# A change to a kernel

A Trainium2 kernel in raw Bass. Each change is traced through the code before it is run; then its result is given, and at the end why.

## The inputs

From the reference program:

~~~python
kernel_name = 'mk_adj_resnorm_d2_adj_r2_c0cbb4'
_drawn_inputs = setup_inputs
def setup_inputs(seed: int=0):
    np.random.seed(seed)
    _w = jnp.asarray
    def _rec_inputs():
        import jax
        import jax.numpy as jnp
        _gk = jax.random.key(seed)
        x = -0.006082 + 1.001 * jax.random.normal(jax.random.fold_in(_gk, 1), (64, 128, 64), jnp.float32)
        _a = jax.random.bernoulli(jax.random.fold_in(_gk, 2), 0.125, (64, 128, 128))
        _a = jnp.logical_or(_a, jnp.swapaxes(_a, -1, -2))
        _a = jnp.logical_or(_a, jnp.eye(128, dtype=bool))
        _af = _a.astype(jnp.float32)
        _af = _af * jax.random.uniform(jax.random.fold_in(_gk, 3), (64, 128, 128), jnp.float32, 0.05, 4.42607)
        adj = _af
        return (x, adj)
    x, adj = _rec_inputs()
    def _L0_gnn_setup():
        import jax, jax.numpy as jnp
        import numpy as np
        key = jax.random.key(seed)
        ks = jax.random.split(key, 6)
        B, N, F, H, O = (2, 256, 64, 192, 64)
        x = jax.random.normal(ks[0], (B, N, F), dtype=jnp.float32)
        adj = jax.random.normal(ks[1], (B, N, N), dtype=jnp.float32)
        W1 = jax.random.normal(ks[2], (2 * F, H), dtype=jnp.float32) * (1.0 / np.sqrt(2 * F))
        b1 = jax.random.normal(ks[3], (H,), dtype=jnp.float32) * 0.02
        W2 = jax.random.normal(ks[4], (H, O), dtype=jnp.float32) * (1.0 / np.sqrt(H))
        b2 = jax.random.normal(ks[5], (O,), dtype=jnp.float32) * 0.02
        return {'x': x, 'adj': adj, 'W1': W1, 'b1': b1, 'W2': W2, 'b2': b2}
    _L0_gnn_all = _L0_gnn_setup()
    _L0_gnn_in = {k: v for k, v in _L0_gnn_all.items() if k in ('W1', 'b1', 'W2', 'b2')}
    del _L0_gnn_all
    def _L1_gnn_setup():
        import jax, jax.numpy as jnp
        import numpy as np
        B, L, C, OUT = (32, 512, 64, 64)
        BN_EPS = 1e-05
        key = jax.random.key(seed)
        kH, kA, kW = jax.random.split(key, 3)
        H = jax.random.normal(kH, (B, L, C), dtype=jnp.float32)
        A = jax.random.uniform(kA, (B, L, L), dtype=jnp.float32)
        gamma = jnp.ones((C,), jnp.float32)
        beta = jnp.zeros((C,), jnp.float32)
        W = jax.random.normal(kW, (C, OUT), dtype=jnp.float32) * 0.05
        b = jnp.zeros((OUT,), jnp.float32)
        return {'H': H, 'A': A, 'gamma': gamma, 'beta': beta, 'W': W, 'b': b}
    _L1_gnn_all = _L1_gnn_setup()
    _L1_gnn_in = {k: v for k, v in _L1_gnn_all.items() if k in ('gamma', 'beta', 'W', 'b')}
    del _L1_gnn_all
    return {'x': x, 'adj': adj, 'L0_gnn_W1': _L0_gnn_in['W1'], 'L0_gnn_b1': _L0_gnn_in['b1'], 'L0_gnn_W2': _L0_gnn_in['W2'], 'L0_gnn_b2': _L0_gnn_in['b2'], 'L1_gnn_gamma': _L1_gnn_in['gamma'], 'L1_gnn_beta': _L1_gnn_in['beta'], 'L1_gnn_W': _L1_gnn_in['W'], 'L1_gnn_b': _L1_gnn_in['b']}
def setup_inputs(seed=0):
    import zlib
    import numpy as np
    out = dict(_drawn_inputs(seed))
    spreads = {'L1_gnn_gamma': (1.0, 0.2), 'L1_gnn_beta': (0.0, 0.1), 'L1_gnn_b': (0.0, 0.1)}
    factors = {'L0_gnn_b1': 6.339, 'L0_gnn_b2': 8.0}
    for name, (base, spread) in spreads.items():
        noise = np.random.default_rng([zlib.crc32(name.encode()), seed]).standard_normal(out[name].shape)
        drawn = base * np.exp(spread * noise) if base else spread * noise
        out[name] = jnp.asarray(drawn.astype(out[name].dtype))
    for name, factor in factors.items():
        out[name] = (out[name] * factor).astype(out[name].dtype)
    return out
~~~

## The kernel

This version passes the check below. Parts that the changes do not touch are left out, as marked.

~~~python
import concourse.bass as bass
from concourse import mybir
from contextlib import ExitStack
def gnn_kernel(nc, x, adj, W1, b1, W2, b2, gamma, beta, W, bvec, out):
    f32, bf16 = mybir.dt.float32, mybir.dt.bfloat16
    ALU, ACT, AX = mybir.AluOpType, mybir.ActivationFunctionType, mybir.AxisListType
    NB, N, F = x.shape
    H = W1.shape[1]
    EPS = 1e-5
    HU = 4
    UNITS = H // HU
    SETS = 8
    C1, HQ = 3, 2
    HH = H // 2
    HALF_UNITS = UNITS // 2
    PARTS = 3
    PROWS, QROWS = PARTS, PARTS * HU
    QP0 = PROWS * SETS
    BANKS = 4
    LAG = 4
    RING = 4
    BIG = float(2 ** 60)
    PAIRS = NB // 2
    EU = UNITS // 2
    WLOADS, QSTORES = SETS, C1
    assert UNITS == SETS * C1 * HQ and N == 128 and 2 * F == 128
    ctx = ExitStack()
    with ctx:
        def sb(name, shape, dt=f32):
            return ctx.enter_context(nc.sbuf_tensor(name, shape, dt))
        def sem(name):
            return ctx.enter_context(nc.semaphore(name))
        GB = 8
        GROUPS = NB // GB
        wq = [sb(f"wq{i}", [128, C1, SETS, HQ, N]) for i in range(2)]
        mv = [sb(f"mv{i}", [128, HU, C1, HQ, N]) for i in range(2)]
        tparts = [sb(f"tparts{i}", [HH, PARTS, 2, HQ, N]) for i in range(2)]
        at_all = sb("at_all", [128, NB, N])
        x_all = sb("x_all", [128, NB, F])
        x1t_all = sb("x1t_all", [128, PAIRS, N])
# ... lines 41 to 52 left out
        d_all = sb("d_all", [128, NB])
# ... lines 54 to 59 left out
        half_up = sb("half_up", [128, NB])
        half_down = sb("half_down", [128, NB])
        ident = sb("ident", [128, 128])
# ... lines 63 to 65 left out
        ones = sb("ones", [1, 128])
# ... lines 67 to 79 left out
        lw = sb("lw", [128, F])
        lb_row = sb("lb_row", [1, F])
# ... lines 82 to 84 left out
        bn_st = sb("bn_st", [128, 8, 6])
        bn_mv = sb("bn_mv", [128, 2])
        bn = sb("bn", [128, 8])
        w_bn = sb("w_bn", [128, 2, F])
        shift = sb("shift", [F, N])
        e_all = sb("e_all", [128, F])
        rs_all = sb("rs_all", [128, NB])
        sd_all = sb("sd_all", [128, NB])
        l1_tiles = wq[0][:, :, :, :, :].rearrange("p c s q k -> p (c s q k)").rearrange(
            "p (t b f) -> p t b f", b=GB, f=F)
        xe, ys, zz, zl, y2, yf = ([l1_tiles[:, 2 * t + i] for i in range(2)] for t in range(6))
        g_st = sb("g_st", [128, GB, 6])
        g_mv = sb("g_mv", [128, GB, 2])
        g_rstd = sb("g_rstd", [128, GB])
        d_bank = [ctx.enter_context(nc.psum_tensor(f"d_bank{i}", [128, 512], f32)) for i in range(BANKS)]
        s_bank = [ctx.enter_context(nc.psum_tensor(f"s_bank{i}", [128, 512], f32)) for i in range(2)]
        bx = ctx.enter_context(nc.psum_tensor("bx", [128, 512], f32))
        by = ctx.enter_context(nc.psum_tensor("by", [128, 512], f32))
        q_dram = [nc.dram_tensor(f"q_scratch{i}", (SETS, HU, PARTS, C1, HQ * N), f32, kind="Internal").ap()
                  for i in range(2)]
        p_dram = [nc.dram_tensor(f"p_scratch{i}", (PARTS, HH, HQ * N), f32, kind="Internal").ap()
                  for i in range(2)]
# ... lines 107 to 118 left out
        d_done, masks_made = sem("d_done"), sem("masks_made")
# ... lines 120 to 124 left out
        x1t_psum, x1t_copied = sem("x1t_psum"), sem("x1t_copied")
        t_step, q_step, pow_consts = sem("t_step"), sem("q_step"), sem("pow_consts")
        var_ready, rstd_step, rstd_ready = sem("var_ready"), sem("rstd_step"), sem("rstd_ready")
        bn_var, bn_rstd, g_var, g_rstd_ready = sem("bn_var"), sem("bn_rstd"), sem("g_var"), sem("g_rstd_ready")
        bn_ready, bn_comb, wbn_ready, e_psum = sem("bn_ready"), sem("bn_comb"), sem("wbn_ready"), sem("e_psum")
        rs_ready, xw_psum, xe_ready, ys_ready = sem("rs_ready"), sem("xw_psum"), sem("xe_ready"), sem("ys_ready")
        ay_psum, zz_ready, zl_ready = sem("ay_psum"), sem("zz_ready"), sem("zl_ready")
        zd_ready, y2_ready, mv_ready, yc_ready = sem("zd_ready"), sem("y2_ready"), sem("mv_ready"), sem("yc_ready")
        yf_ready, out_stored = sem("yf_ready"), [sem(f"out_stored{i}") for i in range(2)]
        block = ctx.enter_context(nc.Block())
        def hi(ap):
            return ap.bitcast(bf16)
        def graphs(eng, program):
            program(0, 0, True, False)
            program(1, 1, False, False)
            with eng.Fori(1, PAIRS - 1) as pair:
                program(2 * pair, 0, False, False)
                program(2 * pair + 1, 1, False, False)
            program(NB - 2, 0, False, False, True)
            program(NB - 1, 1, False, True, True)
        @block.sync
        def _(sp):
# ... lines 147 to 151 left out
            sp.dma_start(b2_row[:, :], b2.rearrange("(a h) -> a h", a=1)).then_inc(b_in, 16)
            sp.dma_start(lb_row[:, :], bvec.rearrange("(a h) -> a h", a=1)).then_inc(b_in, 16)
            for i in range(2):
                sp.dma_start(a_in[i][:, :], adj[i]).then_inc(a_loaded[i], 16)
            sp.dma_start(w2_sb[:, :, :], W2.rearrange("(t h) o -> h t o", t=2)).then_inc(w2_in, 16)
            for i in range(2):
                rows = slice(F * i, F * i + F)
                sp.dma_start(lw[rows], W).then_inc(l1_in, 16)
                sp.dma_start(gb[rows, 0:1], gamma.rearrange("(c a) -> c a", a=1)).then_inc(l1_in, 16)
                sp.dma_start(gb[rows, 1:2], beta.rearrange("(c a) -> c a", a=1)).then_inc(l1_in, 16)
            sp.dma_start(x_all[:, :, :], x.rearrange("b j f -> j b f")).then_inc(x_all_in, 16)
            def value(v):
                if isinstance(v, int):
                    return v
                reg = sp.alloc_register()
                sp.reg_mov(reg, v)
                return sp.snap(reg, donate=True)
            def counts(n):
                return {"parts": value(n + 1), "wq_before": value(16 * WLOADS * (n - 1)),
                        "mv_before": value(16 * (n - 1)), "d_before": value(EU * (n - 1)),
                        "q_stored": value(16 * QSTORES * (n + 1)), "p_stored": value(16 * (n + 1))}
# ... lines 173 to 194 left out
            operands(counts(0), 0, True)
            def graph(b, par, first, last, last_pair=False):
                ahead, done, pairs_done = value(b + 2), value(b + 1), value(b // 2 + 1)
                cnt = counts(b + 1)
                if not last_pair:
                    sp.wait_ge(at_psum, done)
                    sp.wait_ge(d_done, done)
                    sp.dma_start(a_in[par][:, :], adj[bass.ds(ahead, 1)].rearrange("a j k -> (a j) k"))\
                        .then_inc(a_loaded[par], 16)
# ... lines 204 to 209 left out
            graphs(sp, graph)
            for g in range(GROUPS):
                sp.wait_ge(yf_ready, g + 1)
                sp.dma_start(out[GB * g:GB * g + GB].rearrange("b j o -> j b o"), yf[g % 2][:, :, :])\
                    .then_inc(out_stored[g % 2], 16)
            for i in range(2):
                sp.wait_ge(out_stored[i], 16 * (GROUPS // 2))
        @block.gpsimd
        def _(pool):
            steps = [0]
            def link(ins):
                steps[0] += 1
                ins.then_inc(pool_step, 1)
                pool.wait_ge(pool_step, steps[0])
            nc.gpsimd.memset(eps[:, :], EPS).then_inc(pow_consts, 1)
            nc.gpsimd.memset(half_up[:, :], 0.5).then_inc(pow_consts, 1)
            nc.gpsimd.memset(half_down[:, :], -0.5).then_inc(pow_consts, 1)
            link(nc.gpsimd.memset(pat_w[:, :], 0.0))
            for i in range(PROWS):
# ... lines 229 to 240 left out
            for i in range(2):
                nc.gpsimd.memset(qn[i][:, PARTS], 1.0).then_inc(qn_ones, 1)
            def split_t(n, par):
                for t in (1, 0):
                    pool.wait_ge(t_copied, 2 * n + 2 - t)
                    for i in range(1, PARTS):
                        part = tparts[par][:, i, t].rearrange("p q k -> p (q k)")
# ... lines 248 to 252 left out
            def split_q(n, par):
                pool.wait_ge(pq_copied, n + 1)
                nc.gpsimd.tensor_tensor(pn[par][:, :], pn[par][:, :], b1_all[:, :], ALU.add).then_inc(q_step, 1)
                for i in range(1, PARTS):
                    t = qn[par]
                    if i == 2:
                        pool.wait_ge(q_step, 2 * n + 2)
                    nc.gpsimd.tensor_tensor(t[:, i], t[:, i - 1], hi(t[:, i - 1])[:, 1::2], ALU.subtract)\
                        .then_inc(q_step if i == 1 else q_split, 1)
            def finish_hm(o, par, first):
                pool.wait_ge(s_copied, 2 * o + 2)
                if not first:
                    pool.wait_ge(hmt_psum, o)
                nc.gpsimd.tensor_tensor(hm[:, :, :], pn[par][:, :].rearrange("p (t h) -> p t h", t=2),
                                        sums[par][:, :, PARTS], ALU.mult).then_inc(hm_step, 1)
                for i in range(PARTS):
                    pool.wait_ge(hm_step, PARTS * o + i + 1)
                    nc.gpsimd.tensor_tensor(hm[:, :, :], hm[:, :, :], sums[par][:, :, i], ALU.subtract)\
                        .then_inc(hm_ready if i == PARTS - 1 else hm_step, 1)
            def rstd(o):
                pool.wait_ge(var_ready, o + 1)
                nc.gpsimd.tensor_tensor(ln_var[:, :], ln_mv[:, 1:2], eps[:, 0:1], ALU.add).then_inc(rstd_step, 1)
                pool.wait_ge(rstd_step, o + 1)
                nc.gpsimd.tensor_tensor(ln_rstd[:, :], ln_var[:, :], half_down[:, 0:1], ALU.pow)\
                    .then_inc(rstd_ready, 1)
            pool.wait_ge(pow_consts, 3)
            pool.wait_ge(bias_ready, 1)
            split_t(0, 0)
            split_q(0, 0)
            def graph(b, par, first, last, last_pair=False):
                if not last:
                    split_t(b + 1, 1 - par)
# ... lines 285 to 288 left out
                    split_q(b + 1, 1 - par)
                if par == 0 and not first:
                    keep_x1(b)
            def keep_x1(b):
                pool.wait_ge(x1_ready, b)
                pool_copy = nc.gpsimd.tensor_copy(x_all[:, bass.ds(b - 2, 2)], x1[:, :, :])
                pool_copy.then_inc(x1_kept, 1)
            graphs(pool, graph)
            finish_hm(NB - 1, 1, False)
            rstd(NB - 1)
            keep_x1(NB)
            pool.wait_ge(d_done, NB)
            nc.gpsimd.tensor_tensor(sd_all[:, :], d_all[:, :], half_up[:, :], ALU.pow).then_inc(rs_ready, 1)
            nc.gpsimd.tensor_tensor(rs_all[:, :], d_all[:, :], half_down[:, :], ALU.pow).then_inc(rs_ready, 1)
            pool.wait_ge(bn_var, 1)
            nc.gpsimd.tensor_tensor(bn[:, 4:5], bn[:, 3:4], half_down[:, 0:1], ALU.pow).then_inc(bn_rstd, 1)
            for g in range(GROUPS):
                i = g % 2
                b0 = GB * g
                pool.wait_ge(xe_ready, g + 1)
                if g == 0:
                    pool.wait_ge(rs_ready, 2)
                if g >= 2:
                    pool.wait_ge(ay_psum, g - 1)
                nc.gpsimd.tensor_tensor(ys[i][:, :, :], xe[i][:, :, :],
                                        rs_all[:, b0:b0 + GB].unsqueeze(2).broadcast_to([128, GB, F]), ALU.mult)\
                    .then_inc(ys_ready, 1)
                pool.wait_ge(zz_ready, g + 1)
                nc.gpsimd.tensor_tensor(zz[i][:, :, :], xe[i][:, :, :], zz[i][:, :, :], ALU.subtract)\
                    .then_inc(zd_ready, 1)
                pool.wait_ge(zl_ready, g + 1)
                if g == 0:
                    pool.wait_ge(x1_kept, PAIRS)
                if g >= 2:
                    pool.wait_ge(yc_ready, g - 1)
                nc.gpsimd.tensor_tensor(y2[i][:, :, :], zl[i][:, :, :], x_all[:, b0:b0 + GB], ALU.add)\
                    .then_inc(y2_ready, 1)
                pool.wait_ge(mv_ready, g + 1)
                nc.gpsimd.tensor_tensor(y2[i][:, :, :], y2[i][:, :, :],
                                        g_mv[:, :, 0:1].broadcast_to([128, GB, F]), ALU.subtract)\
                    .then_inc(yc_ready, 1)
                pool.wait_ge(g_var, g + 1)
                nc.gpsimd.tensor_tensor(g_rstd[:, :], g_rstd[:, :], half_down[:, 0:GB], ALU.pow)\
                    .then_inc(g_rstd_ready, 1)
        @block.scalar
        def _(act):
            act.wait_ge(pats_ready, 1)
            nc.scalar.activation(mv[0][:, :, :, :, :].rearrange("p h c q k -> p h (c q k)"),
                                 pat_m[:, :].unsqueeze(2).broadcast_to([128, HU, C1 * HQ * N]), ACT.Copy)\
# ... lines 338 to 341 left out
            def copy_xt(pair):
                act.wait_ge(xt_psum, pair + 1)
                nc.scalar.activation(xt[:, :], by[:, 0:N], ACT.Copy).then_inc(xt_copied, 1)
            def copy_t_q(n, par, first_use):
                act.wait_ge(t_psum, n + 1)
                if not first_use:
                    act.wait_ge(q_stored, 16 * QSTORES * (n - 1))
                    act.wait_ge(p_stored, 16 * (n - 1))
                nc.scalar.activation(tparts[par][:, 0, 1].rearrange("p q k -> p (q k)"),
                                     bx[0:HH, HQ * N:2 * HQ * N], ACT.Copy).then_inc(t_copied, 1)
            def copy_t_p(par):
                for q in range(HQ):
                    ins = nc.scalar.activation(tparts[par][:, 0, 0, q], bx[0:HH, N * q:N * q + N], ACT.Identity,
                                               bias=b1t_all[:, q:q + 1])
                ins.then_inc(t_copied, 1)
            def copy_at(n):
                act.wait_ge(at_psum, n + 1)
                nc.scalar.activation(at_all[:, bass.ds(n, 1)].rearrange("p a k -> p (a k)"), by[:, 0:N], ACT.Copy)\
                    .then_inc(at_copied, 1)
            def copy_pq(n, par, first_use):
                act.wait_ge(pq_psum, n + 1)
                if not first_use:
                    act.wait_ge(contracted, UNITS * (n - 1))
                    act.wait_ge(hm_ready, n - 1)
                nc.scalar.activation(pn[par][:, :], bx[:, 0:H], ACT.Copy)
                nc.scalar.activation(qn[par][:, 0], bx[:, H:2 * H], ACT.Copy).then_inc(pq_copied, 1)
            def copy_sums(b, par, half, first_use):
                act.wait_ge(contracted, UNITS * b + HALF_UNITS * (half + 1))
                if not first_use and half == 0:
                    act.wait_ge(hm_ready, b - 1)
                nc.scalar.activation(sums[par][:, half].rearrange("p i h -> p (i h)"),
                                     s_bank[half][:, 0:(PARTS + 1) * HH], ACT.Copy).then_inc(s_copied, 1)
            def copy_hmt(o, first_use):
                act.wait_ge(hmt_psum, o + 1)
                if not first_use:
                    act.wait_ge(l0_psum, o)
                nc.scalar.activation(hm_t[:, :, :].rearrange("p t k -> p (t k)"), by[0:HH, 0:2 * N], ACT.Copy)\
                    .then_inc(hmt_copied, 1)
            def copy_x1t(pair):
                act.wait_ge(x1t_psum, pair + 1)
                nc.scalar.activation(x1t_all[:, bass.ds(pair, 1)].rearrange("p a k -> p (a k)"), by[:, 0:N], ACT.Copy)\
                    .then_inc(x1t_copied, 1)
# ... lines 384 to 389 left out
            nc.scalar.preload_act_table(ACT.Sigmoid)
            def graph(b, par, first, last, last_pair=False):
                for v in range(EU):
                    act.wait_ge(d_for_act, EU * b + v + 1)
                    if not (first and v < RING):
                        act.wait_ge(contracted, UNITS * b + 2 * (v - RING) + 1)
                    nc.scalar.activation(ind_a[v % RING][:, :], d_bank[2 * v % BANKS][:, :], ACT.Sigmoid, scale=BIG)\
                        .then_inc(act_ind, 1)
# ... lines 398 to 416 left out
            copy_sums(NB - 1, 1, 1, True)
            copy_hmt(NB - 1, False)
            copy_x1t(PAIRS - 1)
        @block.vector
        def _(dve):
            steps = [0]
            def link(ins):
                steps[0] += 1
                ins.then_inc(dve_step, 1)
                dve.wait_ge(dve_step, steps[0])
            link(nc.vector.memset(ones[:, :], 1.0))
            for i in range(2):
                link(nc.vector.memset(w_nat[i][:, :, :], 0.0))
                link(nc.vector.memset(w_t[i][:, :, :, :], 0.0))
            link(nc.vector.memset(w_bn[:, :, :], 0.0))
# ... lines 432 to 437 left out
            def even_units(ap, a, b):
                return ap.rearrange("p (v k h) -> p v k h", k=2, h=HU)[:, a:b, 0]
# ... lines 440 to 443 left out
            def reorder(dst, src):
                for q in range(HQ):
                    ins = nc.vector.tensor_copy(
                        dst[:, q].rearrange("p (m c) -> p c m", c=C1),
                        src.rearrange("p (c q m) -> p c q m", c=C1, q=HQ)[:, :, q])
                return ins
# ... lines 450 to 456 left out
            dve.wait_ge(ident_ready, 1)
            nc.vector.tensor_scalar(neg_big[:, :], ident[:, :], -BIG, None, ALU.mult).then_inc(weights_ready, 1)
            dve.wait_ge(bias_psum, 1)
            link(nc.vector.tensor_copy(b1_all[:, :], by[:, 0:H]))
# ... lines 461 to 466 left out
            def degree(n, par):
                dve.wait_ge(a_loaded[par], 16 * (n // 2 + 1))
                nc.vector.tensor_reduce(d_all[:, bass.ds(n, 1)], a_in[par][:, :], AX.X, ALU.add).then_inc(d_done, 1)
            def make_masks(n, par):
                dve.wait_ge(at_copied, n + 1)
                at = at_all[:, bass.ds(n, 1)].rearrange("p a k -> p (a k)")
                nc.vector.tensor_scalar(mask[par][:, :], at, 0.0, None, ALU.is_gt)
                nc.vector.tensor_scalar(nmask[par][:, :], at, 0.0, None, ALU.is_le).then_inc(masks_made, 1)
            def norm_step(o, par, k):
                xo = x_all[:, bass.ds(o, 1)].rearrange("p a f -> p (a f)")
                if k == 0:
                    dve.wait_ge(l0_psum, o + 1)
                    if par == 0 and not (isinstance(o, int) and o == 0):
                        dve.wait_ge(x1_kept, o // 2)
                        dve.wait_ge(x1t_psum, o // 2)
                    nc.vector.tensor_tensor(x1[:, par], xo, bx[:, 0:F], ALU.add).then_inc(l0_added, 1)
                elif k == 1:
                    dve.wait_ge(l0_added, o + 1)
                    nc.vector.bn_stats(ln_stats[:, :], x1[:, par]).then_inc(ln_step, 1)
                elif k == 2:
                    nc.vector.bn_aggr(ln_mv[:, :], ln_stats[:, :]).then_inc(var_ready, 1)
                elif k == 3:
                    dve.wait_ge(rstd_ready, o + 1)
                    nc.vector.tensor_scalar(x1[:, par], x1[:, par], ln_mv[:, 0:1], ln_rstd[:, 0:1],
                                            ALU.subtract, ALU.mult).then_inc(x1_ready, 1)
# ... lines 492 to 507 left out
            dve.wait_ge(x_all_in, 16)
            def graph(b, par, first, last, last_pair=False):
                for w in range(EU):
                    if w == 16 and not first:
# ... lines 512 to 515 left out
                    nc.vector.scalar_tensor_tensor(
                        out=ind_v[w % RING][:, :].rearrange("p (h k) -> p h k", k=N),
                        in0=d_bank[(2 * w + 1) % BANKS][:, :].rearrange("p (h k) -> p h k", k=N), scalar=0.0,
                        in1=mask[par][:, :].unsqueeze(1).broadcast_to([128, HU, N]),
                        op0=ALU.is_gt, op1=ALU.mult).then_inc(dve_ind, 1)
                    if w == 2 and not last:
                        degree(b + 1, 1 - par)
                    if w in (14, 15, 16, 20) and not first:
                        norm_step(b - 1, 1 - par, min(w - 14, 3))
                    if w == 18 and not last:
                        make_masks(b + 1, 1 - par)
            graphs(dve, graph)
            for k in range(4):
                if k == 2:
                    dve.wait_ge(ln_step, NB)
                norm_step(NB - 1, 1, k)
            dve.wait_ge(x1t_copied, PAIRS)
            x1t_flat = x1t_all[:, :, :].rearrange("p a k -> p (a k)")
            for i in range(8):
                w = PAIRS * N // 8
                link(nc.vector.bn_stats(bn_st[:, i], x1t_flat[:, w * i:w * i + w]))
            nc.vector.bn_aggr(bn_mv[:, :], bn_st[:, :, :].rearrange("p a b -> p (a b)")).then_inc(bn_ready, 1)
            dve.wait_ge(bn_comb, 1)
            link(nc.vector.tensor_copy(bn[:, 0:3], bx[:, 0:3]))
            link(nc.vector.tensor_tensor(bn[:, 3:4], bn[:, 2:3], bn[:, 2:3], ALU.mult))
            nc.vector.tensor_scalar(bn[:, 3:4], bn[:, 3:4], bn[:, 1:2], EPS, ALU.add, ALU.add).then_inc(bn_var, 1)
            dve.wait_ge(bn_rstd, 1)
            dve.wait_ge(l1_in, 96)
            link(nc.vector.tensor_tensor(bn[:, 5:6], bn[:, 4:5], gb[:, 0:1], ALU.mult))
            link(nc.vector.tensor_tensor(bn[:, 6:7], bn[:, 0:1], bn[:, 5:6], ALU.mult))
            link(nc.vector.tensor_tensor(bn[:, 7:8], gb[:, 1:2], bn[:, 6:7], ALU.subtract))
            for i in range(2):
                r = slice(F * i, F * i + F)
                link(nc.vector.tensor_scalar(w_bn[r, i], lw[r], bn[r, 5:6], None, ALU.mult))
            nc.vector.tensor_copy(shift[:, :], bn[0:F, 7:8].broadcast_to([F, N])).then_inc(wbn_ready, 1)
            dve.wait_ge(e_psum, 1)
            link(nc.vector.tensor_copy(e_all[:, :], by[:, 0:F]))
            for g in range(GROUPS):
                i = g % 2
                b0 = GB * g
                dve.wait_ge(xw_psum, g + 1)
                if g >= 2:
                    dve.wait_ge(zd_ready, g - 1)
                nc.vector.tensor_tensor(xe[i][:, :, :], d_bank[i][:, :].rearrange("p (b f) -> p b f", f=F),
                                        e_all[:, :].unsqueeze(1).broadcast_to([128, GB, F]), ALU.add)\
                    .then_inc(xe_ready, 1)
                dve.wait_ge(ay_psum, g + 1)
                if g >= 2:
                    dve.wait_ge(zl_ready, g - 1)
                nc.vector.tensor_tensor(zz[i][:, :, :], d_bank[2 + i][:, :].rearrange("p (b f) -> p b f", f=F),
                                        sd_all[:, b0:b0 + GB].unsqueeze(2).broadcast_to([128, GB, F]), ALU.mult)\
                    .then_inc(zz_ready, 1)
                dve.wait_ge(zd_ready, g + 1)
                if g >= 2:
                    dve.wait_ge(y2_ready, g - 1)
                nc.vector.scalar_tensor_tensor(out=zl[i][:, :, :], in0=zz[i][:, :, :], scalar=0.01,
                                               in1=zz[i][:, :, :], op0=ALU.mult, op1=ALU.max).then_inc(zl_ready, 1)
                dve.wait_ge(y2_ready, g + 1)
                if g >= 1:
                    dve.wait_ge(yc_ready, g)
                for k in range(GB):
                    ins = nc.vector.bn_stats(g_st[:, k], y2[i][:, k])
                link(ins)
                for k in range(GB):
                    ins = nc.vector.bn_aggr(g_mv[:, k], g_st[:, k])
                ins.then_inc(mv_ready, 1)
                dve.wait_ge(mv_ready, g + 1)
                nc.vector.tensor_scalar(g_rstd[:, :], g_mv[:, :, 1], EPS, None, ALU.add).then_inc(g_var, 1)
                dve.wait_ge(g_rstd_ready, g + 1)
                dve.wait_ge(yc_ready, g + 1)
                if g >= 2:
                    dve.wait_ge(out_stored[i], 16 * (g // 2))
                nc.vector.tensor_tensor(yf[i][:, :, :], y2[i][:, :, :],
                                        g_rstd[:, :].unsqueeze(2).broadcast_to([128, GB, F]), ALU.mult)\
                    .then_inc(yf_ready, 1)
        @block.tensor
        def _(pe):
            def transpose_xt(pair):
                pe.wait_ge(x_loaded, 16 * (pair + 1))
                nc.tensor.transpose(by[:, 0:N], x_in[:, :, :].rearrange("p b f -> p (b f)"), ident[:, :])\
                    .then_inc(xt_psum, 1)
            def transpose_at(n, par):
                pe.wait_ge(a_loaded[par], 16 * (n // 2 + 1))
                nc.tensor.transpose(by[:, 0:N], a_in[par][:, :], ident[:, :]).then_inc(at_psum, 1)
            def project_t(n, par):
                for t in range(2):
                    for q in range(HQ):
                        k = (HQ * t + q) * N
                        ins = nc.tensor.matmul(bx[0:HH, k:k + N], w_t[par][:, t, q], xt[:, :], start=True, stop=True)
                ins.then_inc(t_psum, 1)
            def project_pq(n, par):
                nc.tensor.matmul(bx[:, 0:2 * H], xt[:, :], w_nat[par][:, :, :].rearrange("p t h -> p (t h)"),
                                 start=True, stop=True).then_inc(pq_psum, 1)
            def transpose_hm(o):
                pe.wait_ge(hm_ready, o + 1)
                for t in range(2):
                    ins = nc.tensor.transpose(by[0:HH, N * t:N * t + N], hm[:, t], ident[:, :])
                ins.then_inc(hmt_psum, 1)
            def layer0(o, par):
                pe.wait_ge(hmt_copied, o + 1)
                for t in range(2):
                    nc.tensor.matmul(bx[:, 0:F], hm_t[:, t], w2_sb[:, t], start=(t == 0), stop=False)
                for i in range(PARTS):
                    ins = nc.tensor.matmul(bx[:, 0:F], mask[par][:, :], hi(b2_parts[:, i])[:, 1::2],
                                           start=False, stop=(i == PARTS - 1))
                ins.then_inc(l0_psum, 1)
            def transpose_x1(pair):
                pe.wait_ge(x1_ready, 2 * pair + 2)
                nc.tensor.transpose(by[:, 0:N], x1[:, :, :].rearrange("p b f -> p (b f)"), ident[:, :])\
                    .then_inc(x1t_psum, 1)
# ... lines 626 to 729 left out
            graphs(pe, graph)
            pe.wait_ge(act_ind, EU * NB)
            pe.wait_ge(dve_ind, EU * NB)
            for u in range(UNITS - LAG, UNITS):
                contract(u, 1)
            pe.wait_ge(hmt_copied, NB - 1)
            transpose_hm(NB - 1)
            pe.wait_ge(l0_added, NB - 1)
            layer0(NB - 1, 1)
            transpose_x1(PAIRS - 1)
            pe.wait_ge(bn_ready, 1)
            nc.tensor.matmul(bx[:, 0:2], havg[:, :], bn_mv[:, :], start=True, stop=True)
            nc.tensor.matmul(bx[:, 2:3], hdif[:, :], bn_mv[:, 0:1], start=True, stop=True).then_inc(bn_comb, 1)
            pe.wait_ge(wbn_ready, 1)
            nc.tensor.matmul(by[:, 0:F], shift[:, :], lw[0:F], start=True, stop=False)
            nc.tensor.matmul(by[:, 0:F], ones[:, :], lb_row[:, :], start=False, stop=True).then_inc(e_psum, 1)
            def project_x(g):
                if g >= 2:
                    pe.wait_ge(xe_ready, g - 1)
                for k in range(GB // 2):
                    ins = nc.tensor.matmul(d_bank[g % 2][:, 2 * F * k:2 * F * k + 2 * F],
                                           x1t_all[:, GB // 2 * g + k], w_bn[:, :, :].rearrange("p a f -> p (a f)"),
                                           start=True, stop=True)
                ins.then_inc(xw_psum, 1)
            project_x(0)
            for g in range(GROUPS):
                if g + 1 < GROUPS:
                    project_x(g + 1)
                pe.wait_ge(ys_ready, g + 1)
                if g >= 2:
                    pe.wait_ge(zz_ready, g - 1)
                for k in range(GB):
                    ins = nc.tensor.matmul(d_bank[2 + g % 2][:, F * k:F * k + F], at_all[:, GB * g + k],
                                           ys[g % 2][:, k], start=True, stop=True)
                ins.then_inc(ay_psum, 1)
_INS = ["x", "adj", "L0_gnn_W1", "L0_gnn_b1", "L0_gnn_W2", "L0_gnn_b2",
        "L1_gnn_gamma", "L1_gnn_beta", "L1_gnn_W", "L1_gnn_b"]
_OUTS = [((64, 128, 64), "float32")]
def kernel(**inputs):
# ... lines 769 to 774 left out
    for name in _INS:
        a = _np.ascontiguousarray(inputs[name])
        arrays[f"in_{name}_dram"] = a
        args.append(nc.dram_tensor(f"in_{name}_dram", a.shape, _mybir.dt.from_np(a.dtype), kind="ExternalInput").ap())
    for i, (shape, dtype) in enumerate(_OUTS):
        dt = _mybir.dt.from_np(_np.dtype(dtype))
        args.append(nc.dram_tensor(f"out_{i}_dram", shape, dt, kind="ExternalOutput").ap())
# ... lines 782 to 785 left out
~~~

## The check

Each version is built for the chip and then run in the instruction-level simulator with its race detector on. The run must end, and the outputs must be finite and agree with the reference within bounds. A version can fail by a data race, a semaphore race, a deadlock, NaN or inf, wrong values, a read of memory that it has not written, or a refusal by the build. The simulator fills memory that was never written with NaN and refuses most reads of bytes that still belong to an earlier tile.

## Change 1, to the kernel above

~~~diff
--- before.py
+++ after.py
@@ -86,20 +86,26 @@
         bn_mv = sb("bn_mv", [128, 2])
         bn = sb("bn", [128, 8])
         w_bn = sb("w_bn", [128, 2, F])
-        shift = sb("shift", [F, N])
-        e_all = sb("e_all", [128, F])
+        shift = sb("shift", [F, PARTS])
+        e_parts = sb("e_parts", [PARTS, PARTS, F])
+        e_sel = sb("e_sel", [PARTS, F])
+        ones_bf = sb("ones_bf", [PARTS, N], bf16)
         rs_all = sb("rs_all", [128, NB])
         sd_all = sb("sd_all", [128, NB])
-        l1_tiles = wq[0][:, :, :, :, :].rearrange("p c s q k -> p (c s q k)").rearrange(
-            "p (t b f) -> p t b f", b=GB, f=F)
-        xe, ys, zz, zl, y2, yf = ([l1_tiles[:, 2 * t + i] for i in range(2)] for t in range(6))
-        g_st = sb("g_st", [128, GB, 6])
-        g_mv = sb("g_mv", [128, GB, 2])
-        g_rstd = sb("g_rstd", [128, GB])
+        l1_tiles = [t[:, :, :, :, :].rearrange("p c s q k -> p (c s q k)").rearrange(
+            "p (t b f) -> p t b f", b=GB, f=F) for t in wq]
+        xe, ys = ([l1_tiles[i][:, g] for g in range(GROUPS)] for i in range(2))
+        zz = [l1_tiles[g // 4][:, GROUPS + g % 4] for g in range(GROUPS)]
+        g_st = [sb(f"g_st{i}", [128, GB, 6]) for i in range(2)]
+        g_mv = [sb(f"g_mv{i}", [128, GB, 2]) for i in range(2)]
+        g_scale = [sb(f"g_scale{i}", [128, GB]) for i in range(2)]
+        g_shift = [sb(f"g_shift{i}", [128, GB]) for i in range(2)]
         d_bank = [ctx.enter_context(nc.psum_tensor(f"d_bank{i}", [128, 512], f32)) for i in range(BANKS)]
         s_bank = [ctx.enter_context(nc.psum_tensor(f"s_bank{i}", [128, 512], f32)) for i in range(2)]
         bx = ctx.enter_context(nc.psum_tensor("bx", [128, 512], f32))
         by = ctx.enter_context(nc.psum_tensor("by", [128, 512], f32))
+        x_bank = [d_bank[0], d_bank[1], s_bank[0], s_bank[1]]
+        a_bank = [d_bank[2], d_bank[3], bx, by]
         q_dram = [nc.dram_tensor(f"q_scratch{i}", (SETS, HU, PARTS, C1, HQ * N), f32, kind="Internal").ap()
                   for i in range(2)]
         p_dram = [nc.dram_tensor(f"p_scratch{i}", (PARTS, HH, HQ * N), f32, kind="Internal").ap()
@@ -125,12 +131,14 @@
         x1t_psum, x1t_copied = sem("x1t_psum"), sem("x1t_copied")
         t_step, q_step, pow_consts = sem("t_step"), sem("q_step"), sem("pow_consts")
         var_ready, rstd_step, rstd_ready = sem("var_ready"), sem("rstd_step"), sem("rstd_ready")
-        bn_var, bn_rstd, g_var, g_rstd_ready = sem("bn_var"), sem("bn_rstd"), sem("g_var"), sem("g_rstd_ready")
-        bn_ready, bn_comb, wbn_ready, e_psum = sem("bn_ready"), sem("bn_comb"), sem("wbn_ready"), sem("e_psum")
+        bn_var, bn_rstd = sem("bn_var"), sem("bn_rstd")
+        stats_made, bn_ready, bn_comb, wbn_ready, e_psum = sem("stats_made"), sem("bn_ready"), sem("bn_comb"), sem("wbn_ready"), sem("e_psum")
+        shift_ready, e_ready = sem("shift_ready"), sem("e_ready")
         rs_ready, xw_psum, xe_ready, ys_ready = sem("rs_ready"), sem("xw_psum"), sem("xe_ready"), sem("ys_ready")
-        ay_psum, zz_ready, zl_ready = sem("ay_psum"), sem("zz_ready"), sem("zl_ready")
-        zd_ready, y2_ready, mv_ready, yc_ready = sem("zd_ready"), sem("y2_ready"), sem("mv_ready"), sem("yc_ready")
-        yf_ready, out_stored = sem("yf_ready"), [sem(f"out_stored{i}") for i in range(2)]
+        ay_psum, zz_ready, zd_ready, zl_ready = sem("ay_psum"), sem("zz_ready"), sem("zd_ready"), sem("zl_ready")
+        y2_ready, g_mv_ready = sem("y2_ready"), sem("g_mv_ready")
+        g_step, g_ready, yf_ready = sem("g_step"), sem("g_ready"), sem("yf_ready")
+        out_stored = sem("out_stored")
         block = ctx.enter_context(nc.Block())
         def hi(ap):
             return ap.bitcast(bf16)
@@ -210,10 +218,9 @@
             graphs(sp, graph)
             for g in range(GROUPS):
                 sp.wait_ge(yf_ready, g + 1)
-                sp.dma_start(out[GB * g:GB * g + GB].rearrange("b j o -> j b o"), yf[g % 2][:, :, :])\
-                    .then_inc(out_stored[g % 2], 16)
-            for i in range(2):
-                sp.wait_ge(out_stored[i], 16 * (GROUPS // 2))
+                sp.dma_start(out[GB * g:GB * g + GB].rearrange("b j o -> j b o"), x_all[:, GB * g:GB * g + GB])\
+                    .then_inc(out_stored, 16)
+            sp.wait_ge(out_stored, 16 * GROUPS)
         @block.gpsimd
         def _(pool):
             steps = [0]
@@ -289,6 +296,10 @@
                     split_q(b + 1, 1 - par)
                 if par == 0 and not first:
                     keep_x1(b)
+                if last:
+                    pool.wait_ge(d_done, NB)
+                    nc.gpsimd.tensor_tensor(sd_all[:, :], d_all[:, :], half_up[:, :], ALU.pow).then_inc(rs_ready, 1)
+                    nc.gpsimd.tensor_tensor(rs_all[:, :], d_all[:, :], half_down[:, :], ALU.pow).then_inc(rs_ready, 1)
             def keep_x1(b):
                 pool.wait_ge(x1_ready, b)
                 pool_copy = nc.gpsimd.tensor_copy(x_all[:, bass.ds(b - 2, 2)], x1[:, :, :])
@@ -297,39 +308,35 @@
             finish_hm(NB - 1, 1, False)
             rstd(NB - 1)
             keep_x1(NB)
-            pool.wait_ge(d_done, NB)
-            nc.gpsimd.tensor_tensor(sd_all[:, :], d_all[:, :], half_up[:, :], ALU.pow).then_inc(rs_ready, 1)
-            nc.gpsimd.tensor_tensor(rs_all[:, :], d_all[:, :], half_down[:, :], ALU.pow).then_inc(rs_ready, 1)
             pool.wait_ge(bn_var, 1)
             nc.gpsimd.tensor_tensor(bn[:, 4:5], bn[:, 3:4], half_down[:, 0:1], ALU.pow).then_inc(bn_rstd, 1)
-            for g in range(GROUPS):
-                i = g % 2
-                b0 = GB * g
+            def subtract(g):
                 pool.wait_ge(xe_ready, g + 1)
-                if g == 0:
-                    pool.wait_ge(rs_ready, 2)
-                if g >= 2:
-                    pool.wait_ge(ay_psum, g - 1)
-                nc.gpsimd.tensor_tensor(ys[i][:, :, :], xe[i][:, :, :],
-                                        rs_all[:, b0:b0 + GB].unsqueeze(2).broadcast_to([128, GB, F]), ALU.mult)\
-                    .then_inc(ys_ready, 1)
                 pool.wait_ge(zz_ready, g + 1)
-                nc.gpsimd.tensor_tensor(zz[i][:, :, :], xe[i][:, :, :], zz[i][:, :, :], ALU.subtract)\
-                    .then_inc(zd_ready, 1)
+                nc.gpsimd.tensor_tensor(zz[g], xe[g], zz[g], ALU.subtract).then_inc(zd_ready, 1)
+            def add_x(g):
                 pool.wait_ge(zl_ready, g + 1)
                 if g == 0:
                     pool.wait_ge(x1_kept, PAIRS)
+                nc.gpsimd.tensor_tensor(x_all[:, GB * g:GB * g + GB], zz[g], x_all[:, GB * g:GB * g + GB], ALU.add)\
+                    .then_inc(y2_ready, 1)
+            def scale_shift(g):
+                i = g % 2
+                pool.wait_ge(g_mv_ready, g + 1)
                 if g >= 2:
-                    pool.wait_ge(yc_ready, g - 1)
-                nc.gpsimd.tensor_tensor(y2[i][:, :, :], zl[i][:, :, :], x_all[:, b0:b0 + GB], ALU.add)\
-                    .then_inc(y2_ready, 1)
-                pool.wait_ge(mv_ready, g + 1)
-                nc.gpsimd.tensor_tensor(y2[i][:, :, :], y2[i][:, :, :],
-                                        g_mv[:, :, 0:1].broadcast_to([128, GB, F]), ALU.subtract)\
-                    .then_inc(yc_ready, 1)
-                pool.wait_ge(g_var, g + 1)
-                nc.gpsimd.tensor_tensor(g_rstd[:, :], g_rstd[:, :], half_down[:, 0:GB], ALU.pow)\
-                    .then_inc(g_rstd_ready, 1)
+                    pool.wait_ge(yf_ready, g - 1)
+                nc.gpsimd.tensor_tensor(g_scale[i][:, :], g_mv[i][:, :, 1], half_down[:, 0:GB], ALU.pow)\
+                    .then_inc(g_step, 1)
+                pool.wait_ge(g_step, g + 1)
+                nc.gpsimd.tensor_tensor(g_shift[i][:, :], g_mv[i][:, :, 0], g_scale[i][:, :], ALU.mult)\
+                    .then_inc(g_ready, 1)
+            for g in range(GROUPS + 3):
+                if g < GROUPS:
+                    subtract(g)
+                if 3 <= g:
+                    scale_shift(g - 3)
+                if 1 <= g <= GROUPS:
+                    add_x(g - 1)
         @block.scalar
         def _(act):
             act.wait_ge(pats_ready, 1)
@@ -417,6 +424,29 @@
             copy_sums(NB - 1, 1, 1, True)
             copy_hmt(NB - 1, False)
             copy_x1t(PAIRS - 1)
+            def copy_xe(g):
+                act.wait_ge(xw_psum, g + 1)
+                nc.scalar.activation(xe[g].rearrange("p b f -> p (b f)"), x_bank[g % 4][:, :], ACT.Copy)\
+                    .then_inc(xe_ready, 1)
+            def leaky(g):
+                act.wait_ge(zd_ready, g + 1)
+                nc.scalar.activation(zz[g], zz[g], ACT.Lrelu, alpha=0.01).then_inc(zl_ready, 1)
+            def normalise(g):
+                act.wait_ge(g_ready, g + 1)
+                for k in range(GB):
+                    y = x_all[:, GB * g + k]
+                    ins = nc.scalar.activation(y, y, ACT.Identity, bias=g_shift[g % 2][:, k:k + 1],
+                                               scale=g_scale[g % 2][:, k:k + 1])
+                ins.then_inc(yf_ready, 1)
+            for g in range(3):
+                copy_xe(g)
+            for g in range(GROUPS + 3):
+                if g < GROUPS:
+                    leaky(g)
+                if g + 3 < GROUPS:
+                    copy_xe(g + 3)
+                if 3 <= g:
+                    normalise(g - 3)
         @block.vector
         def _(dve):
             steps = [0]
@@ -425,6 +455,7 @@
                 ins.then_inc(dve_step, 1)
                 dve.wait_ge(dve_step, steps[0])
             link(nc.vector.memset(ones[:, :], 1.0))
+            link(nc.vector.memset(ones_bf[:, :], 1.0))
             for i in range(2):
                 link(nc.vector.memset(w_nat[i][:, :, :], 0.0))
                 link(nc.vector.memset(w_t[i][:, :, :, :], 0.0))
@@ -524,16 +555,20 @@
                         norm_step(b - 1, 1 - par, min(w - 14, 3))
                     if w == 18 and not last:
                         make_masks(b + 1, 1 - par)
+                    if last_pair and w % 6 == 5 and (w // 6 < 3 or last):
+                        chunk_stats(4 * par + w // 6 - par)
+            def chunk_stats(i):
+                w = PAIRS * N // 8
+                dve.wait_ge(x1t_copied, (i + 1) * PAIRS // 8)
+                nc.vector.bn_stats(bn_st[:, i], x1t_all[:, :, :].rearrange("p a k -> p (a k)")[:, w * i:w * i + w])\
+                    .then_inc(stats_made, 1)
             graphs(dve, graph)
             for k in range(4):
                 if k == 2:
                     dve.wait_ge(ln_step, NB)
                 norm_step(NB - 1, 1, k)
-            dve.wait_ge(x1t_copied, PAIRS)
-            x1t_flat = x1t_all[:, :, :].rearrange("p a k -> p (a k)")
-            for i in range(8):
-                w = PAIRS * N // 8
-                link(nc.vector.bn_stats(bn_st[:, i], x1t_flat[:, w * i:w * i + w]))
+            chunk_stats(7)
+            dve.wait_ge(stats_made, 8)
             nc.vector.bn_aggr(bn_mv[:, :], bn_st[:, :, :].rearrange("p a b -> p (a b)")).then_inc(bn_ready, 1)
             dve.wait_ge(bn_comb, 1)
             link(nc.vector.tensor_copy(bn[:, 0:3], bx[:, 0:3]))
@@ -542,52 +577,60 @@
             dve.wait_ge(bn_rstd, 1)
             dve.wait_ge(l1_in, 96)
             link(nc.vector.tensor_tensor(bn[:, 5:6], bn[:, 4:5], gb[:, 0:1], ALU.mult))
+            for i in range(2):
+                r = slice(F * i, F * i + F)
+                ins = nc.vector.tensor_scalar(w_bn[r, i], lw[r], bn[r, 5:6], None, ALU.mult)
+            ins.then_inc(wbn_ready, 1)
             link(nc.vector.tensor_tensor(bn[:, 6:7], bn[:, 0:1], bn[:, 5:6], ALU.mult))
             link(nc.vector.tensor_tensor(bn[:, 7:8], gb[:, 1:2], bn[:, 6:7], ALU.subtract))
-            for i in range(2):
-                r = slice(F * i, F * i + F)
-                link(nc.vector.tensor_scalar(w_bn[r, i], lw[r], bn[r, 5:6], None, ALU.mult))
-            nc.vector.tensor_copy(shift[:, :], bn[0:F, 7:8].broadcast_to([F, N])).then_inc(wbn_ready, 1)
+            nc.vector.tensor_copy(shift[:, :], bn[0:F, 7:8].broadcast_to([F, PARTS])).then_inc(shift_ready, 1)
             dve.wait_ge(e_psum, 1)
-            link(nc.vector.tensor_copy(e_all[:, :], by[:, 0:F]))
-            for g in range(GROUPS):
+            link(nc.vector.tensor_copy(e_parts[:, 0], by[0:PARTS, 0:F]))
+            for i in range(1, PARTS):
+                link(nc.vector.tensor_tensor(e_parts[:, i], e_parts[:, i - 1], hi(e_parts[:, i - 1])[:, 1::2],
+                                             ALU.subtract))
+            link(nc.vector.tensor_scalar(e_sel[:, :], e_parts[:, 0], ident[0:PARTS, 0:1], None, ALU.mult))
+            for i in range(1, PARTS):
+                ins = nc.vector.scalar_tensor_tensor(out=e_sel[:, :], in0=e_parts[:, i], scalar=ident[0:PARTS, i:i + 1],
+                                                     in1=e_sel[:, :], op0=ALU.mult, op1=ALU.add)
+                if i < PARTS - 1:
+                    link(ins)
+            ins.then_inc(e_ready, 1)
+            def grouped(bank):
+                return bank[:, :].rearrange("p (b f) -> p b f", f=F)
+            def scale_x(g):
+                dve.wait_ge(xw_psum, g + 1)
+                nc.vector.tensor_tensor(ys[g], grouped(x_bank[g % 4]),
+                                        rs_all[:, GB * g:GB * g + GB].unsqueeze(2).broadcast_to([128, GB, F]),
+                                        ALU.mult).then_inc(ys_ready, 1)
+            def scale_ax(g):
+                dve.wait_ge(ay_psum, g + 1)
+                nc.vector.tensor_tensor(zz[g], grouped(a_bank[g % 4]),
+                                        sd_all[:, GB * g:GB * g + GB].unsqueeze(2).broadcast_to([128, GB, F]),
+                                        ALU.mult).then_inc(zz_ready, 1)
+            def stats(g):
                 i = g % 2
-                b0 = GB * g
-                dve.wait_ge(xw_psum, g + 1)
+                dve.wait_ge(y2_ready, g + 1)
+                for k in range(GB):
+                    ins = nc.vector.bn_stats(g_st[i][:, k], x_all[:, GB * g + k])
+                link(ins)
                 if g >= 2:
-                    dve.wait_ge(zd_ready, g - 1)
-                nc.vector.tensor_tensor(xe[i][:, :, :], d_bank[i][:, :].rearrange("p (b f) -> p b f", f=F),
-                                        e_all[:, :].unsqueeze(1).broadcast_to([128, GB, F]), ALU.add)\
-                    .then_inc(xe_ready, 1)
-                dve.wait_ge(ay_psum, g + 1)
+                    dve.wait_ge(g_ready, g - 1)
+                for k in range(GB):
+                    ins = nc.vector.bn_aggr(g_mv[i][:, k], g_st[i][:, k])
+                link(ins)
+                nc.vector.tensor_scalar(g_mv[i][:, :, 0], g_mv[i][:, :, 0], -1.0, None, ALU.mult)
+                nc.vector.tensor_scalar(g_mv[i][:, :, 1], g_mv[i][:, :, 1], EPS, None, ALU.add).then_inc(g_mv_ready, 1)
+            dve.wait_ge(rs_ready, 2)
+            for g in range(2):
+                scale_x(g)
+            for g in range(GROUPS + 2):
+                if g < GROUPS:
+                    scale_ax(g)
+                if g + 2 < GROUPS:
+                    scale_x(g + 2)
                 if g >= 2:
-                    dve.wait_ge(zl_ready, g - 1)
-                nc.vector.tensor_tensor(zz[i][:, :, :], d_bank[2 + i][:, :].rearrange("p (b f) -> p b f", f=F),
-                                        sd_all[:, b0:b0 + GB].unsqueeze(2).broadcast_to([128, GB, F]), ALU.mult)\
-                    .then_inc(zz_ready, 1)
-                dve.wait_ge(zd_ready, g + 1)
-                if g >= 2:
-                    dve.wait_ge(y2_ready, g - 1)
-                nc.vector.scalar_tensor_tensor(out=zl[i][:, :, :], in0=zz[i][:, :, :], scalar=0.01,
-                                               in1=zz[i][:, :, :], op0=ALU.mult, op1=ALU.max).then_inc(zl_ready, 1)
-                dve.wait_ge(y2_ready, g + 1)
-                if g >= 1:
-                    dve.wait_ge(yc_ready, g)
-                for k in range(GB):
-                    ins = nc.vector.bn_stats(g_st[:, k], y2[i][:, k])
-                link(ins)
-                for k in range(GB):
-                    ins = nc.vector.bn_aggr(g_mv[:, k], g_st[:, k])
-                ins.then_inc(mv_ready, 1)
-                dve.wait_ge(mv_ready, g + 1)
-                nc.vector.tensor_scalar(g_rstd[:, :], g_mv[:, :, 1], EPS, None, ALU.add).then_inc(g_var, 1)
-                dve.wait_ge(g_rstd_ready, g + 1)
-                dve.wait_ge(yc_ready, g + 1)
-                if g >= 2:
-                    dve.wait_ge(out_stored[i], 16 * (g // 2))
-                nc.vector.tensor_tensor(yf[i][:, :, :], y2[i][:, :, :],
-                                        g_rstd[:, :].unsqueeze(2).broadcast_to([128, GB, F]), ALU.mult)\
-                    .then_inc(yf_ready, 1)
+                    stats(g - 2)
         @block.tensor
         def _(pe):
             def transpose_xt(pair):
@@ -740,28 +783,41 @@
             pe.wait_ge(bn_ready, 1)
             nc.tensor.matmul(bx[:, 0:2], havg[:, :], bn_mv[:, :], start=True, stop=True)
             nc.tensor.matmul(bx[:, 2:3], hdif[:, :], bn_mv[:, 0:1], start=True, stop=True).then_inc(bn_comb, 1)
+            def project_x(g):
+                if g >= 4:
+                    pe.wait_ge(xe_ready, g - 3)
+                    pe.wait_ge(ys_ready, g - 3)
+                for k in range(GB // 2):
+                    nc.tensor.matmul(x_bank[g % 4][:, 2 * F * k:2 * F * k + 2 * F],
+                                     x1t_all[:, GB // 2 * g + k], w_bn[:, :, :].rearrange("p a f -> p (a f)"),
+                                     start=True, stop=True, skip_group_check=True)
+            def add_e(g):
+                nc.tensor.matmul(x_bank[g % 4][:, :].rearrange("p (b f) -> p b f", f=F), ones_bf[:, :],
+                                 hi(e_sel[:, :])[:, 1::2].unsqueeze(1).broadcast_to([PARTS, GB, F]),
+                                 start=False, stop=True, skip_group_check=True).then_inc(xw_psum, 1)
             pe.wait_ge(wbn_ready, 1)
-            nc.tensor.matmul(by[:, 0:F], shift[:, :], lw[0:F], start=True, stop=False)
-            nc.tensor.matmul(by[:, 0:F], ones[:, :], lb_row[:, :], start=False, stop=True).then_inc(e_psum, 1)
-            def project_x(g):
-                if g >= 2:
-                    pe.wait_ge(xe_ready, g - 1)
-                for k in range(GB // 2):
-                    ins = nc.tensor.matmul(d_bank[g % 2][:, 2 * F * k:2 * F * k + 2 * F],
-                                           x1t_all[:, GB // 2 * g + k], w_bn[:, :, :].rearrange("p a f -> p (a f)"),
-                                           start=True, stop=True)
-                ins.then_inc(xw_psum, 1)
-            project_x(0)
+            for g in range(2):
+                project_x(g)
+            pe.wait_ge(shift_ready, 1)
+            nc.tensor.matmul(by[0:PARTS, 0:F], shift[:, :], lw[0:F], start=True, stop=False)
+            nc.tensor.matmul(by[0:PARTS, 0:F], ones[:, 0:PARTS], lb_row[:, :], start=False, stop=True)\
+                .then_inc(e_psum, 1)
+            for g in range(2, 4):
+                project_x(g)
+            pe.wait_ge(e_ready, 1)
+            for g in range(4):
+                add_e(g)
             for g in range(GROUPS):
-                if g + 1 < GROUPS:
-                    project_x(g + 1)
                 pe.wait_ge(ys_ready, g + 1)
-                if g >= 2:
-                    pe.wait_ge(zz_ready, g - 1)
+                if g >= 4:
+                    pe.wait_ge(zz_ready, g - 3)
                 for k in range(GB):
-                    ins = nc.tensor.matmul(d_bank[2 + g % 2][:, F * k:F * k + F], at_all[:, GB * g + k],
-                                           ys[g % 2][:, k], start=True, stop=True)
+                    ins = nc.tensor.matmul(a_bank[g % 4][:, F * k:F * k + F], at_all[:, GB * g + k],
+                                           ys[g][:, k], start=True, stop=True)
                 ins.then_inc(ay_psum, 1)
+                if g + 4 < GROUPS:
+                    project_x(g + 4)
+                    add_e(g + 4)
 _INS = ["x", "adj", "L0_gnn_W1", "L0_gnn_b1", "L0_gnn_W2", "L0_gnn_b2",
         "L1_gnn_gamma", "L1_gnn_beta", "L1_gnn_W", "L1_gnn_b"]
 _OUTS = [((64, 128, 64), "float32")]
~~~

### Trace

1. The hunks in order.
- Allocations: `shift` becomes [64,3]. `e_parts`, `e_sel` and `ones_bf` are new. `xe`, `ys` and `zz` spread over `wq[0]` and `wq[1]`. `g_st`, `g_mv`, `g_scale` and `g_shift` come in pairs. `x_bank` and `a_bank` name four banks each.
- Semaphores: new ones for stats, shift, e and group steps; one `out_stored`.
- SP: stores from `x_all`.
- Pool: the `rs_ready` powers move into the last graph; then `subtract`, `add_x`, `scale_shift`.
- ACT: `copy_xe`, `leaky`, `normalise`.
- DVE: `ones_bf` memset, `chunk_stats`, earlier `w_bn`, the e split, `scale_x`, `scale_ax`, `stats`.
- PE: `project_x` without an increment, `add_e` with `start=False`, a three-row e product.

2. Tiles. One `wq` has 3·8·2·128 = 6144 values per partition, 12 tiles of 512. `xe` takes 0..7 of `wq[0]`, `ys` 0..7 of `wq[1]`, and `zz[g]` takes tile 8+g%4 of `wq[g//4]`. There is no overlap and index 11 is the last. The first writes follow `xw_psum`, which PE raises after its last `contract`, so old weights are dead. The body of `contract` is left out.

3. Size. Growth is about 1.5 KiB per partition against about 0.8 KiB removed, so no sum is needed.

4. `chunk_stats`. EU = 24. For b=62, `w//6 < 3` gives w = 5, 11, 17, so i = 0, 1, 2. For b=63, w = 5, 11, 17, 23 give 4+w//6−1 = 3, 4, 5, 6. Chunk 7 follows. Each slot is filled once. Chunk 6 needs `x1t_copied` 28, well behind the pairs finished by graph 63. `stats_made` reaches 8 before `bn_aggr`. The `def` stands before `graphs(dve, graph)`.

5. Moved powers. `if last` is true only for graph 63. `d_done` reaches 64 from `degree(63, 1)`, issued in graph 62. DVE waits `rs_ready` 2 before `scale_x` and reads `sd_all` later. Closed.

6. e path. PE waits `shift_ready`, writes `by[0:3, 0:64]`, and raises `e_psum`. DVE splits by truncated halves with a link between dependent steps. `e_sel` row i gets part i through `ident[0:3, i:i+1]`; other rows contribute zero. Its high halves over three rows sum to e. `ones_bf` was written in DVE's prologue, and `e_ready` comes later on that queue. The values are finite and all written.

7. `w_bn`. Two `tensor_scalar` with one increment on the second: VectorE is strict FIFO by the Trainium skill's page on TensorE, and both write disjoint halves. The zero blocks come from the prologue memset, linked.

8. Bank reuse. `d_bank` 0..3 were read by indicators, and PE waits `act_ind` and `dve_ind` at EU·NB. `s_bank` reads end with `s_copied`; Pool needs it for `hm_ready` 64, which `transpose_hm(63)` waits for. `bx` columns 0:3 are read before `bn_var`. `a_bank[2]` and `a_bank[3]` start after `ys_ready` 3 and 4, behind `e_ready`. For g=4, `xe_ready` 1 and `ys_ready` 1 release `x_bank[0]` from both readers. For g=7 the values are 4. These are ordered.

9. Do two engines touch one bank together? `copy_xe(g)` and `scale_x(g)` both wait only `xw_psum` g+1 and both read `x_bank[g % 4]`. The Trainium skill's page "PSUM — Partial Sum Buffer" says ScalarE and VectorE reads of one bank and quadrant at once also collide on the chip. Nothing orders these two reads. They conflict in no byte value, so whether the check's race detector counts a pair of reads is not shown. This stays a possible B.

10. Cycle hunt. Start: PE adds e to 0..3, ACT copies 0..2, DVE scales 0 and 1. PE g=0 gives `ay_psum` 1, DVE `zz_ready` 1, Pool `subtract(0)`, ACT `leaky(0)`. PE then projects 4 with both counts at 1. Pool g=1 does `add_x(0)`. DVE g=2 needs `xw_psum` 5, present, then runs `stats(0)`. Pool g=3 runs `scale_shift(0)`, ACT g=3 `normalise(0)`. DVE g=4 `stats(2)` waits `g_ready` 1, already raised at Pool g=3. Pool g=5 `scale_shift(2)` waits `yf_ready` 1, met at ACT g=3. At the tail DVE g=9 does `stats(7)`, Pool g=10 `scale_shift(7)`, ACT g=10 `normalise(7)`. No cycle appears.

11. Output in place. `add_x` writes `x_all`, DVE reads it after `y2_ready`, ACT rewrites it after `g_ready`, which descends from `g_mv_ready`, and SP reads after `yf_ready`. y·rstd − mean·rstd is the intended form. Each GpSimd operand is in SBUF, and the PSUM operands are on PE, ACT and DVE only.

12. Does `add_e` truly add? `project_x(0)` issues four matmuls into `x_bank[0]`, columns 0:128, 128:256, 256:384 and 384:512, each `start=True`. The same PSUM page states that a starting matmul clears the written bits of the whole 2 KiB bank over the quadrants it writes, and leaves data in place. M is 128, so all four quadrants are cleared each time. After k=0 the bits of 0:128 are set. The k=1 matmul clears them and sets 128:256. After k=3 only 384:512 are set. The earlier form needed no bits, because nothing accumulated on it and the add was on DVE.

13. `add_e(0)` then writes all 512 columns with `start=False`. By that page it adds where the bit is set and overwrites where clear. Columns 384:512 become x·w + e, while columns 0:384 become e alone. No matmul between restores the bits: only `project_x` of other banks and the `by` product come between. `skip_group_check=True` takes away the group check's objection to such grouping, but not the bits' behaviour.

14. The result by graph: with F=64, graphs 0..5 of each group of eight lose their projection and only 6 and 7 keep it. The same happens for g=4..7, where `project_x(g + 4)` precedes `add_e(g + 4)`. `xe`, `ys`, `zz` and the normalised output all carry the loss. The adjacency product then acts on a per-feature constant times `rs_all`. Everything is finite: variances stay positive with EPS and the residual `x_all`. The error is a whole term in 48 of 64 graphs, far beyond rounding.

15. Weighing. The overwrite in steps 12 to 14 occurs on every schedule, given bank-wide clearing in the simulator, which follows the written bits. The unordered bank reads of step 9 are the rival and would be B if read pairs count. Waits, tiles and counts otherwise hold. The forecast is finite, wrong outputs.

Verdict before the run: it gives wrong values (chance of passing: 17 in 100).

### Result

The version failed with a data race.

~~~text
PsumBankConflict: PSUM bank conflict (core 0): Activation READ(d_bank0) and the earlier DVE READ(d_bank0) both use PSUM bank 0, partitions 0-31, and nothing orders them: the earlier instruction is DVE instruction #2055 and engine Activation is only synchronized with DVE instructions through #2054.
Prior Instruction I-2477 : DVE TensorTensor wait:S[xw_psum]>=1 out=[dt.float32@wq1_set:[[6144, 128], [1, 512]]] in=[dt.float32@d_bank0_set:[[512, 128], [1, 512]], dt.float32@rs_all_set:[[64, 128], [1, 8], [0, 64]]] op=AluOpType.mult  update:S[ys_ready]++1
Current Instruction I-1465 : ACT Activation wait:S[xw_psum]>=1 out=[dt.float32@wq0_set:[[6144, 128], [1, 512]]] in=[dt.float32@d_bank0_set:[[512, 128], [1, 512]], 0, 1, 0] func=ActivationFunctionType.Copy  update:S[xe_ready]++1
~~~

## Trying a fix

Step 9 found it: Activation's read of d_bank0 is `copy_xe(0)`, DVE #2055 is `scale_x(0)`, and Activation knows DVE only through #2054. `copy_xe` needs DVE's `ys_ready`, leaving PE's input path free. Steps 12 to 14 hold too: only k=0 may start each bank.

~~~diff
--- before.py
+++ after.py
@@ -427,4 +427,5 @@
             def copy_xe(g):
                 act.wait_ge(xw_psum, g + 1)
+                act.wait_ge(ys_ready, g + 1)
                 nc.scalar.activation(xe[g].rearrange("p b f -> p (b f)"), x_bank[g % 4][:, :], ACT.Copy)\
                     .then_inc(xe_ready, 1)
@@ -791,5 +792,5 @@
                     nc.tensor.matmul(x_bank[g % 4][:, 2 * F * k:2 * F * k + 2 * F],
                                      x1t_all[:, GB // 2 * g + k], w_bn[:, :, :].rearrange("p a f -> p (a f)"),
-                                     start=True, stop=True, skip_group_check=True)
+                                     start=(k == 0), stop=True, skip_group_check=True)
             def add_e(g):
                 nc.tensor.matmul(x_bank[g % 4][:, :].rearrange("p (b f) -> p b f", f=F), ones_bf[:, :],
~~~

Each `copy_xe(g)` now follows `scale_x(g)`, and PE rewrites the bank only after both counts. `copy_xe(g + 3)` needs DVE work that rests only on earlier ACT steps, so no cycle forms. With one start per bank, columns 128:512 overwrite on clear bits and `add_e` adds everywhere. The remaining risk is a simulator that clears fewer bits, which would leave stale sums, or another fault in the new tail that the race hid. Chance of passing: 80 in 100.

The patched version stopped with an error in the simulator.

~~~text
NotImplementedError: the simulator doesn't model ACTIVATE function Lrelu
~~~

### A second try, on top of the first

The first fault is gone: the run got past the d_bank0 conflict to an activation that the first one hid. The message gives no values, so the bank-start mend is not yet confirmed. The simulator does not model `ACT.Lrelu`, and the change set this off in `leaky`, `nc.scalar.activation(zz[g], zz[g], ACT.Lrelu, alpha=0.01)`, the only printed use. The earlier kernel formed the same values on DVE as the larger of 0.01·z and z, by `scalar_tensor_tensor` with `ALU.mult` and `ALU.max`. A repair has to supply these values between `zd_ready` and `zl_ready`. One ACT activation takes a single tensor and cannot take this maximum of two. On DVE, `leaky(g - 1)` fits after `scale_x(g + 2)` and before `stats(g - 2)`.

~~~diff
--- before.py
+++ after.py
@@ -430,7 +430,4 @@
                 nc.scalar.activation(xe[g].rearrange("p b f -> p (b f)"), x_bank[g % 4][:, :], ACT.Copy)\
                     .then_inc(xe_ready, 1)
-            def leaky(g):
-                act.wait_ge(zd_ready, g + 1)
-                nc.scalar.activation(zz[g], zz[g], ACT.Lrelu, alpha=0.01).then_inc(zl_ready, 1)
             def normalise(g):
                 act.wait_ge(g_ready, g + 1)
@@ -443,6 +440,4 @@
                 copy_xe(g)
             for g in range(GROUPS + 3):
-                if g < GROUPS:
-                    leaky(g)
                 if g + 3 < GROUPS:
                     copy_xe(g + 3)
@@ -610,4 +605,8 @@
                                         sd_all[:, GB * g:GB * g + GB].unsqueeze(2).broadcast_to([128, GB, F]),
                                         ALU.mult).then_inc(zz_ready, 1)
+            def leaky(g):
+                dve.wait_ge(zd_ready, g + 1)
+                nc.vector.scalar_tensor_tensor(out=zz[g], in0=zz[g], scalar=0.01, in1=zz[g],
+                                               op0=ALU.mult, op1=ALU.max).then_inc(zl_ready, 1)
             def stats(g):
                 i = g % 2
@@ -631,4 +630,6 @@
                 if g + 2 < GROUPS:
                     scale_x(g + 2)
+                if 1 <= g <= GROUPS:
+                    leaky(g - 1)
                 if g >= 2:
                     stats(g - 2)
~~~

`leaky` runs for groups 0 to 7, so `zl_ready` still reaches 8. Each `leaky(g - 1)` waits on Pool's `subtract(g - 1)`, whose inputs come from earlier DVE and ACT steps, and `stats(g - 2)` needs only `leaky(g - 2)`, so no cycle forms. The instruction works in place element by element. What remains unproven is `normalise` with a per-partition `scale`, and the written bits in `project_x`; both are expected to hold. Chance of passing: 81 in 100.

The patched version passed the check.

The passing run confirms that the bank order, the single start per bank and `leaky` on DVE hold together; the patched version was not run on a chip, and no run tested the start hunk alone. The patch cures the conflict. It gives up the overlap of `copy_xe(g)` with `scale_x(g)`, and `leaky` on ACT. The `xw_psum` wait in `copy_xe` and the `ys_ready` wait in `project_x` are now implied by others. The second try says that `stats(g - 2)` needs only `leaky(g - 2)`, but it also waits for Pool's `add_x(g - 2)` and, from `stats(2)` on, for `scale_shift(g - 4)`; these rest on earlier steps, so there is still no cycle.

## Why change 1 failed

The rule is the message's: two engines may not both use one PSUM bank and partition range unordered, even if both only read. The PSUM page agrees: on trn2, overlapping ScalarE and VectorE reads of one bank and quadrant raised `PSUM_COLLISION` in 20 of 20 executes, mostly with wrong data. One increment frees both whole-bank reads here, so a chip would probably be harmed. Before the change, DVE alone read `d_bank` for `xe`, and Pool made `ys` from the SBUF copy.

The second stop has another rule: a version must use activation functions that the simulator models. It says nothing of a chip. Before the change, DVE formed the leaky value with a multiply and a maximum.

The trace in hindsight. Step 9 found the exact pair, then left it open: "whether the check's race detector counts a pair of reads is not shown". The result counts the PSUM bank conflict as a data race, and the page it cited includes reads against reads. "They conflict in no byte value" is no defence under a rule by bank. Step 15 then ranked the pair below a value fault, although the missing order is there on every schedule and is met before outputs are compared.

The trace also took `ACT.Lrelu` for granted: step 10 walks through `leaky(0)` as a link in the order, and no step asks whether the simulator models its function. With the reads ordered, the run stopped there.

Steps 12 to 14 name a separate fault that follows from the page: four `start=True` matmuls leave written bits only on columns 384:512. No run reached a comparison of outputs with it in place, so its effect was not shown. The patched version does not have it: `start=(k == 0)` clears once, and later blocks overwrite on clear bits and set them.

Step 3 also undercounts: by shapes the new tiles take 1932 bytes per partition and the removed ones 1056, which is harmless.

To carry over. When a change lets a second engine use a PSUM bank, read or write, check that one access is ordered after the other's completion, directly or through other waits, wherever both touch the same 32-partition quadrant. Two such reads released by the same matmul semaphore, with nothing else to order them, are a bank conflict. Rank such a pair ahead of a value fault that only the final comparison would show. When a change moves work to a new activation function, ask also whether the simulator models it.
